# A change to a kernel

A Trainium2 kernel in Tile. Each change is traced through the code before it is run; then its result is given, and at the end why.

## The inputs

The reference program's inputs, by name, type and shape:

~~~text
L0_attn_hidden_states: float32 [8, 512, 256]
L0_attn_attention_mask: float32 [4, 256]
L0_attn_rel_embeddings: float32 [128, 256]
L0_attn_Wq: float32 [256, 256]
L0_attn_bq: float32 [256]
L0_attn_Wk: float32 [256, 256]
L0_attn_bk: float32 [256]
L0_attn_Wv: float32 [256, 256]
L0_attn_bv: float32 [256]
L0_attn_Wo: float32 [256, 256]
L0_attn_bo: float32 [256]
L0_attn_ln_scale: float32 [256]
L0_attn_ln_bias: float32 [256]
L0_ffn_W1: float32 [1024, 256]
L0_ffn_b1: float32 [1024]
L0_ffn_W2: float32 [256, 1024]
L0_ffn_b2: float32 [256]
L0_ffn_scale: float32 []
L1_attn_Wqkv: float32 [768, 256]
L1_attn_bqkv: float32 [768]
L1_attn_Wproj: float32 [256, 256]
L1_attn_bproj: float32 [256]
L1_ffn_router_weight: float32 [32, 256]
L1_ffn_router_bias: float32 [32]
L1_ffn_gate_w: float32 [32, 128, 256]
L1_ffn_up_w: float32 [32, 128, 256]
L1_ffn_down_w: float32 [32, 256, 128]
L1_ffn_shared_gate_w: float32 [256, 256]
L1_ffn_shared_up_w: float32 [256, 256]
L1_ffn_shared_down_w: float32 [256, 256]
~~~

## The kernel

This version passes the check below. Parts that the changes do not touch are left out, as marked.

~~~python
# ... lines 1 to 6 stand in the diff
from concourse import mybir
from concourse._compat import with_exitstack
from concourse.masks import make_identity
F32 = mybir.dt.float32
I32 = mybir.dt.int32
U32 = mybir.dt.uint32
AF = mybir.ActivationFunctionType
ALU = mybir.AluOpType
AX = mybir.AxisListType
PSUM = bass.MemoryType.PSUM
DRAM = bass.MemoryType.DRAM
P = 128
B, S, H = 8, 512, 256
NT = S // P
NK = H // P
NH, HD = 16, 16
NG = 4
NC = NG // 2
W = 256
WIN = 3 * P
NSHIFT = 4
AHEAD = 5
SCALE = 1.0 / float(np.sqrt(np.float32(48.0)))
FF = 1024
NF = FF // P
NE = 32
TOPK = 4
# ... lines 34 to 37 left out
NS = NTOK * TOPK // P + NE
TILES = 8
ROW = 264
def _batch_norm_stats(nc, pool, tiles, eps, mhalf):
    n = len(tiles)
    mv = pool.tile([P, n, 2], F32, tag=f"mv{n}", name="mv")
    for i, t in enumerate(tiles):
# ... lines 45 to 58 left out
        on = self.pattern[self.n % len(self.pattern)]
# ... lines 60 to 64 left out
def _transpose_rows(nc, psum, evac, outT, tiles, ident):
    n = len(tiles)
    for k in range(NK):
        pt = psum.tile([P, S], F32, tag="misc", name="pt")
        for i, t in enumerate(tiles):
            nc.tensor.transpose(pt[:, i * P : (i + 1) * P], t[:, k * P : (k + 1) * P], ident)
        evac(outT[:, k, :], pt[:, : n * P])
def _l0_attention(nc, tc, a, x, ident, mhalf, carry, prefetch):
    with ExitStack() as ctx:
# ... lines 74 to 78 left out
        ps_t = pool("a_pst", 2, space=PSUM)
# ... lines 80 to 90 left out
        xnT = carry.tile([P, NK, S], F32, tag="xnT0", name="xnT")
        def load(b):
            nc.sync.dma_start(x[b], a["x"][b].rearrange("(t p) c -> p t c", p=P))
        def misc(name):
            if now < 0:
                return ps_t.tile([P, S], F32, tag="pst", name=name)
            return ps_m.tile([P, S], F32, tag="misc", name=name)
        def busy(n, w):
            idle = misc("idle")
            for _ in range(n):
                nc.tensor.matmul(idle, w[:, :P], w[:, :S], start=True, stop=True)
        def turn(b, k):
            pt = misc("pt")
            for t in range(NT):
                nc.tensor.transpose(pt[:, t * P : (t + 1) * P], xns[b % 3][:, t, k * P : (k + 1) * P], ident)
            evac(xnT[:, k, :], pt)
        now = -1
        shift = [dram.tile([4 * P, 2 * W], F32, tag=f"shift{n}", name=f"shift{n}") for n in range(NSHIFT)]
        sm, rows = {}, {}
        vs = [wp.tile([P, NT, 2, NH // 2, 2 * HD], F32, tag=f"v{n}", name=f"v{n}") for n in range(2)]
        winc, cleared = [None] * (2 * NT), list(vs)
        for p in range(2):
            for i, width in ((0, S + 2 * P), (1, S + 3 * P)):
                w = wp.tile([P, 2, width], F32, tag=f"winc{i}{p}", name="winc")
                cleared.append(w)
                winc[2 * i + p], winc[2 * (NT - 1 - i) + p] = w[:, :, :S], w[:, :, width - S :]
        def values(b, t):
            pv = misc("pv")
            for k in range(NK):
                nc.tensor.matmul(
                    pv[:, :H], xnT[:, k, t * P : (t + 1) * P], wv[:, k, :], start=k == 0, stop=k == NK - 1
                )
            by_head = lambda w: w.rearrange("p (h d) -> p h d", d=HD)
            for o in range(2):
                s = slice(o * H // 2, (o + 1) * H // 2)
                nc.vector.tensor_tensor(
                    vs[b % 2][:, t, o, :, HD * o : HD * o + HD], by_head(pv[:, s]), by_head(rows["bv"][:, s]), ALU.add
                )
# ... lines 129 to 144 stand in the diff
                for m in (n, n + 1):
                    nc.scalar.activation(sm[b, g][m], pqs[n], AF.Identity, bias=bias[:, m, g : g + 1], scale=scale)
            return [partial(half, wq, 0, -SCALE), partial(half, wk, 2, 1.0)]
        first = projection(0, 0)
        with tc.tile_pool(name="a_pos", bufs=1) as pp:
            b_rows = {n: pp.tile([P, NH, 32], F32, tag=n, name=n) for n in ("bq", "bk")}
            relT = pp.tile([P, NK, P], F32, tag="relT", name="relT")
            oh = pp.tile([P, 2, W], F32, tag="oh", name="oh")
            tail = pp.tile([P, 2], F32, tag="tail", name="tail")
            nc.sync.dma_start(wk.rearrange("p k h e -> p k (h e)"), a["wk_pad"].rearrange("(k p) m -> p k m", p=P))
            nc.sync.dma_start(relT, a["relT"].rearrange("(k p) m -> p k m", p=P))
            nc.scalar.dma_start(b_rows["bk"].rearrange("p h e -> p (h e)"), a["bk_pad"].partition_broadcast(P))
            nc.sync.dma_start(wq.rearrange("p k h e -> p k (h e)"), a["wq_pad"].rearrange("(k p) m -> p k m", p=P))
            nc.scalar.dma_start(b_rows["bq"].rearrange("p h e -> p (h e)"), a["bq_pad"].partition_broadcast(P))
            nc.sync.dma_start(oh, a["onehot"].rearrange("t p w -> p t w"))
            nc.scalar.dma_start(tail, a["tail"])
            nc.sync.dma_start(wv, a["wv"].rearrange("(k p) m -> p k m", p=P))
            for name in ("bv", "bo", "ln_scale", "ln_bias"):
                rows[name] = (wp if name == "bv" else carry).tile([P, H], F32, tag=name, name=name)
            nc.sync.dma_start(rows["bv"], a["bv"].partition_broadcast(P))
            aside = wp.tile([P, 2, P], F32, tag="aside", name="aside")
            nc.sync.dma_start(aside[:, 0, :], a["later"])
            nc.sync.dma_start(aside[:, 1, :], a["earlier"])
            zeros = pp.tile([P, 8 * W], F32, tag="zeros", name="zeros")
# ... lines 169 to 172 left out
            for name in ("bo", "ln_scale", "ln_bias"):
                nc.sync.dma_start(rows[name], a[name].partition_broadcast(P))
            for b in range(1, 5):
                load(b)
            def normalized(pool, b):
                stats = []
                def measure(t):
                    stats.append(_batch_norm_stats(nc, pool, [x[b][:, i, :] for i in (t, t + 1)], 1e-5, mhalf))
# ... lines 181 to 183 left out
                return [partial(f, t) for f in (measure, norm) for t in (0, 2)]
            ready = normalized(pp, 0)
            measure, norm = ready[:2], ready[2:]
            def position_keys(lhsT, out):
                ps = misc("pk_ps")
# ... lines 189 to 196 left out
            def products():
                for (w, name), e0 in (((wq, "bq"), HD), ((wk, "bk"), HD + 2)):
                    for n, f in enumerate(ends):
                        e = e0 + n
                        for part in (w[:, 0], w[:, 1], b_rows[name]):
                            prod = pp.tile([P, NH, HD], F32, tag="prod", name="prod", bufs=4)
                            nc.gpsimd.tensor_tensor(prod, part[:, :, :HD], f, ALU.mult)
                            nc.vector.tensor_reduce(
                                part[:, :, e : e + 1].rearrange("p h e -> p (h e)"), prod, AX.X, ALU.add
                            )
                            yield
            pb = ps_m.tile([P, S], F32, tag="misc", name="pb")
            def bias_columns(n, name, e):
# ... lines 210 to 212 left out
                for g in range(NG):
                    c = NG * n + g
                    nc.tensor.matmul(
                        pb[:, c : c + 1],
                        row[:, 4 * g : 4 * g + 4, :].rearrange("p h e -> p (h e)"),
                        ident[:, 0:1],
# ... lines 219 to 221 left out
            with tc.manual_schedule():
# ... lines 223 to 227 left out
                for n, c in enumerate((P - 1, 0)):
                    f = pp.tile([P, NH, HD], F32, tag=f"end{n}", name=f"end{n}")
                    position_keys(lambda k: relT[:, k, c : c + 1].to_broadcast([P, P]), f)
                    ends.append(f)
# ... lines 232 to 235 left out
                next(some)
                measure[1]()
                next(some)
                norm[1]()
                for g in range(NG):
                    for t, dst in ((0, posc), (1, posp)):
                        pe = ps_a.tile([P, S], F32, tag="psa", name="pe")
                        nc.tensor.matmul(
                            pe[:, :W], pk[:, 4 * g : 4 * g + 4, :].rearrange("p h e -> p (h e)"), oh[:, t, :], start=True, stop=True
                        )
                        nc.scalar.mul(dst[:, g, :], pe[:, :W], (1.0, -SCALE)[t])
                for t, dst in ((0, posc), (1, posp)):
                    nc.vector.tensor_copy(
                        dst[:, :, W - 1], tail[:, t : t + 1].to_broadcast([P, NG])
                    )
                for _ in range(3):
                    next(some)
                turn(0, 0)
                turn(0, 1)
                values(0, 0)
                values(0, 1)
                bias_columns(0, "bq", HD + 2)
                bias_columns(1, "bq", HD + 3)
                for _ in some:
# ... lines 260 to 269 stand in the diff
                for w in cleared[3:]:
                    nc.vector.memset(w, 0.0)
        sb = pool("a_sb", 2)
        ctx_ps = ps_c.tile([P, S], F32, tag="ctx", name="ctx_ps")
        def near(i):
            lo, hi = max(0, i - 1), min(NT, i + 2)
            return lo, hi, (lo - i + 1) * P, (hi - i + 1) * P
        steps = [(b, g, i, p) for b in range(B) for g in range(NG) for i in range(NT) for p in range(2)]
        wins, totals = {}, {}
        reads, adds = [], []
# ... lines 280 to 289 stand in the diff
            b, g, i, p = steps[u]
            s = sm[b, g]
            pas = [ps_a.tile([P, S], F32, tag="psa", name="pa") for j in range(2)]
            for t, (src, pos) in enumerate(((s[0], posc), (s[2], posp))):
                for pa, rs in zip(pas, heads(p)):
                    nc.tensor.matmul(
                        pa[:, t * W : (t + 1) * W], src[rs, i * P : (i + 1) * P], pos[rs, g, :], start=True, stop=True
                    )
                if t == 0 and between is not None:
                    between()
            st = sb.tile([P, 4, W], F32, tag="strip", name="strip", bufs=3)
            for j in range(2):
                nc.scalar.copy(st[:, 2 * j : 2 * j + 2, :].rearrange("p t w -> p (t w)"), pas[j])
            own = sb.tile([P, 2, 2, P], F32, tag="own", name="own", bufs=3)
            nc.gpsimd.tensor_tensor(
                own,
                aside.unsqueeze(2).to_broadcast([P, 2, 2, P]),
                st[:, :, W - 1 : W].rearrange("p (j t) o -> p t j o", t=2).to_broadcast([P, 2, 2, P]),
                ALU.mult,
            )
            d = shift[u % NSHIFT]
            nc.sync.dma_start(
                bass.AP(d.tensor, d.offset + P + 1, [[2 * W, P], [2 * W * P, 4], [1, W - 1]]), st[:, :, : W - 1]
            )
# ... lines 314 to 322 left out
                            d.offset + t * 2 * W * P + P + c0,
                            [[2 * W - 1, P], [4 * W * P, 2], [1, c1 - c0]],
                        ),
                    )
            def add():
                for t, dst in ((1, wk_[:, :, P : 2 * P]), (0, wc[:, :, i * P : (i + 1) * P])):
                    nc.gpsimd.tensor_tensor(dst, dst, own[:, t], ALU.add)
            reads.append(read)
            adds.append(add)
            if len(reads) > 1:
                reads.pop(0)()
            if len(adds) > 2:
                adds.pop(0)()
            wins[u] = wc, wk_
        def products(n):
            b, g, i, p = steps[n]
            s = sm[b, g]
            scs = [ps_s.tile([P, S], F32, tag="pss", name="sc") for j in range(2)]
            cut = i * P
            def part(side_, c0, c1):
                for sc, rs in zip(scs, heads(p)):
                    nc.tensor.matmul(
                        sc[:, c0:c1], s[side_][rs, cut : cut + P], s[2 + side_][rs, c0:c1], start=c0 == 0, stop=False,
                        skip_group_check=True,
# ... lines 347 to 365 stand in the diff
            low = sb.tile([P, 1], F32, tag="low", name="low", bufs=6)
            nc.vector.tensor_tensor_reduce(e, sc, wins[n][0][:, j, :], 1.0, -LOW, ALU.add, ALU.min, low)
            r = 2 * p + j
# ... lines 369 to 385 stand in the diff
            for m in range(2 * part, 2 * part + 2):
                for r, et in enumerate(ets):
                    nc.tensor.matmul(
                        ctx_ps[32 * r : 32 * r + 32, i * P : (i + 1) * P],
                        vs[b % 2][:, m, g % 2, g // 2 * 4 + r, :],
                        et[:, :, m, :],
                        start=m == 0 and i == 0 and not odd,
                        stop=m == NT - 1 and odd,
                        skip_group_check=True,
                    )
            if part == 0 or i < NT - 1 or not odd:
                return
            c = carry.tile([P, S], F32, tag="cn", name="cn", bufs=2)
            nc.scalar.copy(c, ctx_ps)
            rec = sb.tile([P, NT, 8], F32, tag="rec", name="rec")
            nc.vector.reciprocal(rec, totals.pop((b, g // 2)))
            wide = sb.tile([P, NT, P], F32, tag="wide", name="wide", bufs=1)
            nc.gpsimd.tensor_copy(
                wide.rearrange("p i (r e) -> p i r e", e=HD), rec.unsqueeze(3).to_broadcast([P, NT, 8, HD])
            )
            quotients[b].append(partial(divide, b, c, wide))
        def divide(b, c, wide):
            spread = ps_m.tile([P, S], F32, tag="misc", name="spread")
            for i in range(NT):
                nc.tensor.transpose(spread[:, i * P : (i + 1) * P], wide[:, i, :], ident)
            nc.vector.tensor_tensor(c, c, spread, ALU.mult)
            cns[b].append(c)
        def finish(b):
            xn = xns[b % 3]
            stats = []
            def out(t, bank, pool):
                po = bank("po")
                for g in range(NC):
                    nc.tensor.matmul(
                        po[:, :H], cns[b][g][:, t * P : (t + 1) * P], wo[:, g, :], start=g == 0, stop=g == NC - 1
                    )
                nc.vector.tensor_tensor(xn[:, t, :], xn[:, t, :], po[:, :H], ALU.add)
                nc.gpsimd.tensor_tensor(xn[:, t, :], xn[:, t, :], rows["bo"], ALU.add)
            def measure(t, bank, pool):
                stats.append(_batch_norm_stats(nc, pool, [xn[:, i, :] for i in (t, t + 1)], 1e-7, mhalf))
            def norm(first, bank, pool):
                for t in (first, first + 1):
                    _normalize(nc, xn[:, t, :], xn[:, t, :], *stats[first // 2], t - first)
                    nc.gpsimd.tensor_tensor(xn[:, t, :], xn[:, t, :], rows["ln_scale"], ALU.mult)
                    nc.gpsimd.tensor_tensor(xn[:, t, :], xn[:, t, :], rows["ln_bias"], ALU.add)
                    nc.gpsimd.tensor_tensor(x[b][:, t, :], x[b][:, t, :], xn[:, t, :], ALU.add)
            return [*[partial(out, t) for t in range(NT)], *[partial(f, t) for f in (measure, norm) for t in (0, 2)]]
        plan, quotients = {}, {b: deque() for b in range(B)}
        def slot(steps, fs):
            for n, f in zip(steps, fs):
                plan.setdefault(n, []).append(f)
# ... lines 437 to 456 stand in the diff
                    load(3 + u)
                if u < AHEAD - 1:
                    busy(1, posc[:, 0:2].rearrange("p g w -> p (g w)"))
            es, ets = None, deque()
            for now in range(len(steps) + 3):
                n = now
                if n < len(steps):
                    b, g, i, p = steps[n]
                    if (i, p) == (0, 0):
                        if g % 2 == 0:
                            totals[b, g // 2] = sb.tile([P, NT, 8], F32, tag="totals", name="totals", bufs=2)
                    scs, parts = products(n)
                    parts.pop(0)()
                    more = parts.pop() if parts else None
                    if n + AHEAD < len(steps):
                        strips(n + AHEAD, more)
                    else:
                        if more is not None:
                            more()
# ... lines 476 to 488 stand in the diff
                    weigh(n - 3, four, 0)
                elif n % 2 == 0 and n >= 4:
                    weigh(n - 4, four, 1)
                for f in plan.pop(n, ()):
                    f()
                for f in prefetch.get(n - len(steps), ()):
                    f(misc, sb)
            for n in sorted(plan):
                for f in plan[n]:
                    f()
    return rest
class _FFN:
    def __init__(self, nc, tc, a, x, ident, mhalf, carry, dram, rows):
        self.nc, self.tc, self.a, self.x, self.ident, self.mhalf = nc, tc, a, x, ident, mhalf
        self.carry, self.rows = carry, rows
        self.evac = _Evacuate(nc)
        self.b1 = carry.tile([P, NF], F32, tag="b1", name="b1")
        self.b2 = carry.tile([P, H], F32, tag="b2", name="b2")
        self.scale = carry.tile([P, 1], F32, tag="scale", name="scale")
        self.token_rows = [dram.tile([16, H], F32, tag=f"token_rows{n}", name=f"token_rows{n}") for n in range(2)]
        self.xn, self.xnT, self.stats, self.w = {}, {}, {}, {}
    def constants(self, *_):
        nc, a = self.nc, self.a
# ... lines 512 to 514 left out
    def load(self, *_):
# ... lines 516 to 518 left out
    def load2(self, *_):
# ... lines 520 to 522 left out
    def prefetch(self):
        return {
            -200: [self.constants],
            -12: [self.load],
            -8: [partial(self.measure, 0)],
            -6: [partial(self.norm, 0)],
            -5: [partial(self.turn, 0, 0)],
            -4: [partial(self.turn, 0, 1)],
# ... lines 531 to 533 left out
    def measure(self, b, bank, pool):
# ... lines 535 to 537 left out
    def norm(self, b, bank, pool):
# ... lines 539 to 544 left out
    def even_rows(self, b, half, pool, tag):
        even = pool.tile([P, 4, H], F32, tag=tag, name="even")
        rows = self.token_rows[b % 2].rearrange("(i two) c -> two i c", two=2)[0]
        self.nc.sync.dma_start(even, rows[4 * half : 4 * half + 4].partition_broadcast(P))
        return even
    def spread_first(self, *_):
        self.first = self.even_rows(0, 0, self.carry, "xn2")
    def spread(self, b, pool):
        even = [self.even_rows(b, 0, pool, "even0") if b else self.first, self.even_rows(b, 1, pool, "even1")]
# ... lines 554 to 556 left out
    def turn(self, b, k, bank, pool):
        nc = self.nc
        if k == 0:
            self.xnT[b] = (pool if b else self.carry).tile([P, NK, S], F32, tag="xnT" if b else "xnT0", name="xnT")
        xnT = self.xnT[b]
        pt = bank("pt")
        for t in range(NT):
            nc.tensor.transpose(pt[:, t * P : (t + 1) * P], self.xn[b][:, t, k * P : (k + 1) * P], self.ident)
        self.evac(xnT[:, k, :], pt)
        if k == NK - 1:
            self.odd = self.carry.tile([P, NK, 8], F32, tag="odd", name="odd", bufs=2)
            nc.vector.tensor_scalar(self.odd, xnT[:, :, 2:17:2], self.scale, None, ALU.mult)
    def fold(self, b, n):
        nc = self.nc
        even, w1, w2 = self.w[b]
        for i in range(4):
            if n < 2:
                cols = slice(i * H, (i + 1) * H)
# ... lines 575 to 587 left out
    def run(self, rest, after):
        nc, tc, x, rows = self.nc, self.tc, self.x, self.rows
        with ExitStack() as ctx:
# ... lines 591 to 597 left out
            def bank(name):
                return ps_m.tile([P, S], F32, tag="misc", name=name)
            empty = wp.tile([P, ROW], F32, tag="empty", name="empty")
            spare = wp.tile([P, NS], I32, tag="spare", name="spare")
            def hidden(b, f):
                ph = ps_h.tile([P, S], F32, tag="psh", name="ph")
                for k in range(NK):
                    nc.tensor.matmul(
                        ph, self.w[b][1][:, k, f * P : (f + 1) * P], self.xnT[b][:, k, :], start=k == 0, stop=k == NK - 1
# ... lines 607 to 615 left out
            def fill(n):
                part = slice(n * NS // B, (n + 1) * NS // B)
                to = rows.rearrange("(s p) c -> p s c", p=P)[:, part]
                filled.append(nc.sync.dma_start(to, empty.unsqueeze(1).to_broadcast([P, NS // B, ROW])))
            def number():
                with nc.allow_non_contiguous_dma(reason="a column of rows"):
                    filled.append(
                        nc.sync.dma_start(
                            rows.rearrange("(s p) c -> p s c", p=P)[:, :, H : H + 1].bitcast(I32), spare.unsqueeze(2)
                        )
                    )
            with tc.manual_schedule():
# ... lines 628 to 632 left out
                for b in range(B):
                    hT = sb.tile([P, NF, S], F32, tag="hT", name="hT")
                    for f in range(NF):
                        hidden(b, f)
                        if rest:
                            rest.pop(0)(bank, sb)
# ... lines 639 to 641 left out
                        if b == B - 1:
                            if f == 0:
                                number()
                            elif f == 2:
                                after.measure(0)
                            elif f == 3:
                                after.shift(0)
                            elif f == 4:
                                after.norm(0)
                            continue
                        if f == 0:
                            self.measure(b + 1, bank, sb)
                        elif f == 2:
                            self.norm(b + 1, bank, sb)
# ... lines 656 to 659 left out
                        elif f in (4, 5):
                            self.turn(b + 1, f - 4, bank, sb)
# ... lines 662 to 665 left out
                    if b == 2:
                        after.load()
# ... lines 668 to 671 left out
class _L1Inputs:
# ... lines 673 to 694 left out
    def norm(self, u):
        rstd, shift = self.stats.pop(u)
        xl = self.xl[u] = self.wp.tile([P, NT, H], F32, tag="xl", name="xl")
        for t, rows in enumerate(_halves(self.x, u)):
            self.nc.scalar.activation(
                xl[:, t, :], rows, AF.Identity, bias=shift[:, t : t + 1], scale=rstd[:, t : t + 1]
            )
class _Recorded:
    def __init__(self, engine):
        self.engine, self.last = engine, None
    def __getattr__(self, name):
        def call(*args, **kw):
            self.last = getattr(self.engine, name)(*args, **kw)
            return self.last
        return call
def _l1(nc, tc, a, x, out, ident, mhalf, rows, results, filled, inputs, early):
    U = B
    seen = lambda u: 4 if u % 4 < 2 else 8
    with ExitStack() as ctx:
        pool = lambda name, bufs, **kw: ctx.enter_context(tc.tile_pool(name=name, bufs=bufs, **kw))
        routing, attention = ExitStack(), ExitStack()
        wp = routing.enter_context(tc.tile_pool(name="m_w", bufs=1, side="right"))
        sb = routing.enter_context(tc.tile_pool(name="m_sb", bufs=2, side="right"))
# ... lines 718 to 721 left out
        ps_o = routing.enter_context(tc.tile_pool(name="m_pso", bufs=1, space=PSUM))
# ... lines 723 to 726 left out
        for half in range(2):
            s = slice(half * P, (half + 1) * P)
# ... lines 729 to 734 left out
            shared.append((gate, up, down))
# ... lines 736 to 744 left out
        rb, before, earlier, pages = (consts[n] for n in ("router_bias", "before", "earlier", "pages"))
# ... lines 746 to 758 left out
        scattered = {"rows": [], "results": []}
        def after(ins, others):
            info = mybir.DependencyInfo(mybir.DependencyClass.Sync, mybir.DependencyReason.DATA)
            for o in others:
                tc.add_manual_dep(ins.ins, o.ins.name, info, reason="rows of DRAM")
        def scatter(group, to, index, source, last):
            ins = nc.gpsimd.indirect_dma_start(
                to, bass.IndirectOffsetOnAxis(ap=index, axis=0), source, None, bounds_check=last
            )
            tc.declare_no_dep(ins.ins, group=group, reason="rows are distinct")
            tc.add_to_no_dep_group(group, ins.ins)
            if group == "results":
                tc.declare_no_dep(ins.ins, group="gathers", reason="rows gathered are finished")
            if group == "rows":
                after(ins, filled)
            scattered[group].append(ins)
            return ins
        waiting = deque()
        def pace(free=False):
            for _ in range(min(2, len(waiting))):
                ins = waiting.popleft()()
                if not free:
                    after(ins, [vec.last])
        def busy(n, behind=()):
            idle = quick("idle")
            for _ in range(n):
                ins = nc.tensor.matmul(idle, inputs.wqkv[:, 0, :P], inputs.wqkv[:, 1, :S], start=True, stop=True)
                if behind:
                    after(ins, behind)
# ... lines 788 to 793 left out
        prods, sums, sc, softs, values, turned = {}, {}, {}, {}, {}, {}
# ... lines 795 to 802 left out
        def turn1(u, c):
# ... lines 804 to 806 left out
            for t in range(NT):
                nc.tensor.transpose(pt[:, t * P : (t + 1) * P], inputs.xl[u][:, t, c * P : (c + 1) * P], ident)
            nc.scalar.copy(xlT[u][:, c, :], pt)
        def project(u, c):
            to, tag, bufs = ((q, "q", 3), (k, "k", 6))[c // NK]
            if c % NK == 0:
                to[u] = ap.tile([P, NK, S], F32, tag=tag, name=tag, bufs=bufs)
            pq = quick("pq")
            for i in range(NK):
                nc.tensor.matmul(
                    pq, inputs.wqkv[:, i, c * P : (c + 1) * P], xlT[u][:, i, :], start=i == 0, stop=i == NK - 1
                )
            nc.scalar.activation(to[u][:, c % NK, :], pq, AF.Identity, bias=inputs.bcol[:, c : c + 1])
# ... lines 820 to 857 left out
        def scored(u, g):
            if g == 0:
                sc[u] = ap.tile([P, 8, NT * NH], F32, tag="sc", name="sc")
            pt = quick("pts")
            for t in range(NT):
                nc.tensor.transpose(pt[:, t * P : (t + 1) * P], sums[u, g][:, t * P : (t + 1) * P], ident)
            nc.scalar.copy(
                sc[u][:, 4 * g : 4 * g + 4, :].rearrange("p j (t h) -> p t j h", h=NH),
                pt.rearrange("p (t j e) -> p t j e", t=NT, e=32)[:, :, :, :NH],
            )
        def softmax1(u):
            s = sc[u][:, : seen(u), :]
# ... lines 870 to 873 left out
        def softmax2(u):
            s = sc[u][:, : seen(u), :]
# ... lines 876 to 879 left out
        def weighted(u, m):
            n, r = of_row(u, m)
            values[u, m] = w = ap.tile([P, NT, H], F32, tag="value", name="value", bufs=3)
            vec.tensor_tensor(
# ... lines 884 to 886 left out
                sc[u][:, m, :].rearrange("p (r c) -> p r c", r=2).unsqueeze(3).to_broadcast([P, 2, 2 * NH, HD]),
                ALU.mult,
            )
        def gathered(u, m):
            if m == 0:
                turned[u] = [ps_o.tile([P, S], F32, tag=f"pso{c}", name=f"ao{c}") for c in range(NK)]
            w, last = values.pop((u, m)), m == seen(u) - 1
            for c, ps in enumerate(turned[u]):
                for t in range(NT):
                    nc.tensor.matmul(
                        ps[:, t * P : (t + 1) * P],
                        w[:, t, c * P : (c + 1) * P],
                        ident,
                        start=m == 0 and t == 0,
                        stop=last,
# ... lines 902 to 904 left out
            if last:
                aoT = ap.tile([P, NK, S], F32, tag="aoT", name="aoT")
                for c, ps in enumerate(turned[u]):
                    nc.scalar.copy(aoT[:, c, :], ps)
                turned[u] = aoT
# ... lines 910 to 916 left out
        def projected(u, r):
            po = slow("po")
            for j in range(2):
                t = 2 * r + j
                for c in range(NK):
                    nc.tensor.matmul(
                        po[:, j * H : (j + 1) * H],
                        turned[u][:, c, t * P : (t + 1) * P],
# ... lines 925 to 933 left out
        def norm2(u):
# ... lines 935 to 938 left out
            for t, part in enumerate(_halves(x, u)):
                nc.scalar.activation(
                    xn[u][:, t, :], part, AF.Identity, bias=shift[:, t : t + 1], scale=rstd[:, t : t + 1]
                )
        def copied(u, i):
            nc.scalar.copy(pay[:, :, i, :H], xn[u])
        def turn2(u):
            xT[u] = (sb if u + 1 < U else keep).tile([P, NK, S], F32, tag="xT", name="xT", bufs=1)
            for c in range(NK):
                pt = quick("pt2")
                for t in range(NT):
                    nc.tensor.transpose(pt[:, t * P : (t + 1) * P], xn[u][:, t, c * P : (c + 1) * P], ident)
# ... lines 951 to 962 left out
        def route(u):
# ... lines 964 to 972 left out
            other = grp.unsqueeze(2).to_broadcast([P, NT, 4, 4])
            mine = grp.unsqueeze(3).to_broadcast([P, NT, 4, 4])
            over = sb.tile([P, NT, 4, 4], F32, tag="over", name="over", bufs=1)
            same = sb.tile([P, NT, 4, 4], F32, tag="same", name="same", bufs=1)
            vec.tensor_tensor(over, other, mine, ALU.is_gt)
            vec.tensor_tensor(same, other, mine, ALU.is_equal)
# ... lines 979 to 988 left out
            yield
# ... lines 990 to 1016 left out
        def count(u):
            ps = slow("pc")
            nc.tensor.matmul(ps[:NE, :1], past[:, NT * (u + 1), :], ones[:, :1], start=True, stop=True)
            yield
            whole = sb.tile([NE, 1], I32, tag="whole", name="whole")
            vec.tensor_scalar(whole, ps[:NE, :1], float(P - 1), None, ALU.add)
            vec.tensor_scalar(whole, whole, -P, None, ALU.bitwise_and)
            vec.tensor_copy(room[:, u + 1 : u + 2], whole)
            more = sb.tile([NE, 1], F32, tag="more", name="more")
            vec.tensor_tensor(more, room[:, u + 1 : u + 2], room[:, u : u + 1], ALU.subtract)
            mores[u] = more
        def take(u):
# ... lines 1029 to 1032 left out
            yield
# ... lines 1034 to 1042 left out
        def send(u):
            (sel, w, share), tab = chosen.pop(u), tabs.pop(u)
# ... lines 1045 to 1047 left out
            for i in range(4):
                nc.tensor.matmul(by[:, i, :], tab[:, i : i + 1].to_broadcast([NE, P]), ident[:NE, :NE], start=True, stop=True)
            nc.tensor.matmul(pk, earlier, sel, start=True, stop=False)
            nc.tensor.matmul(pk, ones, past[:, NT * u : NT * u + NT, :], start=False, stop=True)
            yield
# ... lines 1053 to 1065 left out
            slot = sb.tile([P, NT, TOPK], I32, tag="slot", name="slot")
            vec.tensor_scalar(slot, top[:, :, :TOPK], 1.0, None, ALU.subtract)
# ... lines 1068 to 1077 left out
            vec.scalar_tensor_tensor(
                pay[:, :, :, H + 1], weight, ROUTE_SCALE, share.unsqueeze(2).to_broadcast([P, NT, TOPK]), ALU.mult, ALU.mult
            )
            vec.tensor_copy(pay[:, :, :, H].bitcast(I32), dest[:, NT * u : NT * u + NT, :])
            for t in range(NT):
                for i in range(TOPK):
                    waiting.append(
                        partial(scatter, "rows", rows, slot[:, t, i : i + 1].bitcast(U32), pay[:, t, i, :], NS * P - 1)
                    )
        def hidden(u, half):
            gate, up, _ = shared[half]
# ... lines 1089 to 1101 left out
        def add_shared(u, r):
# ... lines 1103 to 1113 left out
            yield
            two = two_tiles(u, r).rearrange("p t c -> p (t c)")
            vec.tensor_tensor(two, two, po, ALU.add)
        def experts():
# ... lines 1118 to 1127 left out
            for c, width in enumerate((P, NS - P)):
                nc.tensor.matmul(
                    ps[:, c * P : c * P + width],
                    index[:, c : c + 1].to_broadcast([P, P]),
                    ident[:, :width],
# ... lines 1133 to 1138 left out
        def at(time, f, *args):
            events.append((time, len(events), partial(f, *args)))
        def hop(f, *args, first, then):
            made = []
            def begin():
                made.append(f(*args))
                next(made[0])
            at(first, begin)
            at(then, lambda: next(made[0], None))
        def prepare(u, t):
            for c in range(NK):
                at(t + 0.6 * c, turn1, u, c)
            for c in range(2 * NK):
                at(t + 1.6 + 1.9 * c + (17 if c >= NK and t > 0 else 0), project, u, c)
# ... lines 1153 to 1184 left out
        def routed(u, t, n):
# ... lines 1186 to 1194 left out
            if u + 2 == U:
                late_shared.append(u)
# ... lines 1197 to 1202 left out
            hop(count, u, first=t + 23.4 + late / 2, then=t + 25.0 + late)
            if u + 2 != U:
                at(t + (30.9 if rear else 19.6 if n == 8 else 18.9), gated, u, 0)
            hop(take, u, first=t + 26.0 + late, then=t + 27.8 + late)
            if u + 2 != U:
                at(t + (31.5 if rear else 29.5 + late), gated, u, 1)
            for i in range(TOPK):
                at(t + 24.6 + late + 1.1 * i, copied, u, i)
            hop(send, u, first=t + 28.0 + late, then=t + 30.5 + late * 1.8)
            for r in range(2 if u + 2 != U else 0):
                hop(add_shared, u, r, first=t + 32.6 + late + r, then=t + 36.5 + late * 2 + 0.7 * r)
# ... lines 1214 to 1240 left out
        with tc.manual_schedule():
            for _, _, f in events:
# ... lines 1243 to 1246 left out
            for u in late_shared:
# ... lines 1248 to 1250 left out
                for r in range(2):
                    for _ in add_shared(u, r):
                        pass
            for ins in scattered["rows"][-5::2]:
                busy(2, [ins])
# ... lines 1256 to 1258 left out
        ps_t = pool("m_pst", 2, space=PSUM)
        ps_e = pool("m_pse", 2, space=PSUM)
        ps_y = pool("m_psy", 2, space=PSUM)
        def fetch(s):
            r = tp.tile([P, ROW], F32, tag="r", name="r", bufs=TILES + 3)
            ins = nc.sync.dma_start(r, rows[s * P : (s + 1) * P, :])
            after(ins, scattered["rows"][-16:])
            return r
        def numbers(s):
            _, found = nc.values_load_multi_w_load_instructions(
# ... lines 1269 to 1272 left out
                skip_runtime_bounds_check_because="all but the bits of an expert's number are masked out",
            )
            return dict(enumerate(found, s))
        def spread(r):
            pt = ps_r.tile([P, S], F32, tag="psr", name="ptr")
            for k in range(NK):
                nc.tensor.transpose(pt[:, k * P : (k + 1) * P], r[:, k * P : (k + 1) * P], ident)
# ... lines 1280 to 1293 left out
        def turned_hidden(hid):
            pt = ps_t.tile([P, S], F32, tag="pst", name="pth")
            nc.tensor.transpose(pt[:, :P], hid, ident)
# ... lines 1297 to 1306 left out
        def gather(u, t, sent):
# ... lines 1308 to 1310 left out
            ins = nc.sync.dma_start(
# ... lines 1312 to 1314 left out
            tc.declare_no_dep(ins.ins, group="results", reason="its results are those sent")
            tc.add_to_no_dep_group("gathers", ins.ins)
            after(ins, sent)
        def add(b, t, part):
            w = z[b, t]
            if part == 0:
                nc.vector.tensor_tensor(w[:, :2, :], w[:, :2, :], w[:, 2:, :], ALU.add)
            else:
                to = _halves(x, b)[t]
                nc.vector.tensor_tensor(to, to, w[:, part - 1, :], ALU.add)
# ... lines 1325 to 1332 left out
        def finish(b, s):
            sent = scattered["results"][-16:]
            for t in range(NT):
                beside.setdefault(s + 3 + 3 * t, []).append(partial(gather, b, t, sent))
                for part in range(3):
                    beside.setdefault(s + 8 + 3 * t + part, []).append(partial(add, b, t, part))
            for r in range(2):
                beside.setdefault(s + 22 + r, []).append(partial(put, b, (r,)))
        with tc.manual_schedule():
            tiles, which, rTs, made, hidTs = {}, {}, {}, {}, {}
            weights = lambda s: store[:, bass.ds(which[s], 1), :].rearrange("p e c -> p (e c)")
            for s in range(TILES):
                tiles[s] = fetch(s)
            for s in range(-3, NS):
# ... lines 1347 to 1350 left out
                if 0 <= s + 2 < NS:
                    if (s + 2) % 8 == 0:
                        which.update(numbers(s + 2))
                    made[s + 2] = expert_hidden(weights(s + 2), rTs.pop(s + 2))
                if 0 <= s + 1 < NS:
                    hidTs[s + 1] = turned_hidden(made.pop(s + 1))
                if s < 0:
                    continue
                result(weights(s), tiles.pop(s), hidTs.pop(s))
# ... lines 1360 to 1369 left out
            for t in range(NT):
                for part in range(3):
                    add(B - 1, t, part)
                put(B - 1, t)
@with_exitstack
def decoder_kernel(ctx: ExitStack, tc: tile.TileContext, a: dict, out: bass.AP):
    nc = tc.nc
    keep = ctx.enter_context(tc.tile_pool(name="keep", bufs=1))
    x = []
    for b in range(B):
        x.append(keep.tile([P, NT, H], F32, tag=f"x{b}", name=f"x{b}"))
    nc.scalar.dma_start(x[0], a["x"][0].rearrange("(t p) c -> p t c", p=P))
    ident = keep.tile([P, P], F32, tag="ident", name="ident")
    make_identity(nc, ident)
    mhalf = keep.tile([P, 8], F32, tag="mhalf", name="mhalf")
    nc.gpsimd.memset(mhalf, -0.5)
    dram = ctx.enter_context(tc.tile_pool(name="sorted", bufs=1, space=DRAM))
    rows = dram.tile([NS * P, ROW], F32, tag="rows", name="rows")
    results = dram.tile([(NTOK * TOPK + NS * P), H], F32, tag="results", name="results")
    with ExitStack() as carried:
        carry = carried.enter_context(tc.tile_pool(name="carry", bufs=1))
        ffn = _FFN(nc, tc, a, x, ident, mhalf, carry, dram, rows)
        rest = _l0_attention(nc, tc, a, x, ident, mhalf, carry, ffn.prefetch())
        with tc.tile_pool(name="early", bufs=1, side="right") as early:
# ... lines 1394 to 1396 left out
            _l1(nc, tc, a, x, out, ident, mhalf, rows, results, filled, inputs, early)
# ... lines 1398 to 1402 left out
def _constants():
    onehot = np.zeros((2, P, W), np.float32)
    j = np.arange(W - 1)
    for t, r in enumerate((127 - j, j - 127)):
# ... lines 1407 to 1417 left out
    tiles = np.arange(NB).reshape(B // 2, 2, 2, 2).transpose(2, 0, 1, 3).reshape(NB)
    before = (i[None, :] < i[:, None]).astype(np.float32).reshape(16)
# ... lines 1420 to 1438 left out
def _experts(gate, up, down):
    first = np.concatenate([gate, up], axis=1).transpose(0, 2, 1).reshape(NE, NK, P, H).transpose(0, 2, 1, 3)
    return np.concatenate([first.reshape(NE, P, NK * H), down.transpose(0, 2, 1)], axis=2)
# ... lines 1442 to 1472 left out
def kernel(**inputs):
    import concourse.bacc as bacc
    from concourse.bass_utils import run_bass_kernel_spmd
# ... lines 1476 to 1486 left out
~~~

## The check

Each version is built for the chip and then run in the instruction-level simulator with its race detector on. The run must end, and the outputs must be finite and agree with the reference within bounds. A version can fail by a data race, a semaphore race, a deadlock, NaN or inf, wrong values, a read of memory that it has not written, or a refusal by the build. The simulator fills memory that was never written with NaN and refuses most reads of bytes that still belong to an earlier tile. Tile gives a tile its slot at its first write; tiles of one tag take their slots in the order in which the code first writes them, while other ready work may be reordered; a deadlock over slots is found when the kernel is built.

## Change 1, to the kernel above

~~~diff
--- before.py
+++ after.py
@@ -1,6 +1,7 @@
 from collections import deque
 from contextlib import ExitStack
 from functools import partial
+from itertools import zip_longest
 import numpy as np
 import concourse.bass as bass
 import concourse.tile as tile
@@ -129,16 +130,16 @@
         def projection(b, g):
             pqs = {}
             def half(w, n, scale, part):
-                if part == 0:
-                    pq = pqs[n] = misc("pq")
-                    for k in range(NK):
-                        nc.tensor.matmul(
-                            pq,
-                            w[:, k, 4 * g : 4 * g + 4, :].rearrange("p h e -> p (h e)"),
-                            xnT[:, k, :],
-                            start=k == 0,
-                            stop=k == NK - 1,
-                        )
+                if part < NK:
+                    if part == 0:
+                        pqs[n] = misc("pq")
+                    nc.tensor.matmul(
+                        pqs[n],
+                        w[:, part, 4 * g : 4 * g + 4, :].rearrange("p h e -> p (h e)"),
+                        xnT[:, part, :],
+                        start=part == 0,
+                        stop=part == NK - 1,
+                    )
                     return
                 if n == 0:
                     sm[b, g] = [sb.tile([P, S], F32, tag=f"sm{m}", name=f"sm{m}") for m in range(4)]
@@ -260,10 +261,12 @@
                     pass
                 values(0, 2)
                 values(0, 3)
-                first[0](0)
+                for k in range(NK):
+                    first[0](k)
                 bias_columns(2, "bk", HD)
                 bias_columns(3, "bk", HD + 1)
-                first[1](0)
+                for k in range(NK):
+                    first[1](k)
                 flat = bias.rearrange("p n g -> p (n g)")
                 nc.vector.tensor_scalar(flat[:, : 2 * NG], pb[:, : 2 * NG], -SCALE, None, ALU.mult)
                 nc.vector.tensor_copy(flat[:, 2 * NG :], pb[:, 2 * NG : 4 * NG])
@@ -280,10 +283,10 @@
         cns = {b: [] for b in range(B)}
         rest = []
         def project(b, g):
-            def whole(f):
-                f(0)
-                f(1)
-            return [partial(whole, f) for f in projection(b, g)]
+            def last(f):
+                f(NK - 1)
+                f(NK)
+            return [part for f in projection(b, g) for part in (partial(f, 0), partial(last, f))]
         def heads(p):
             return [slice(32 * r, 32 * r + 32) for r in (2 * p, 2 * p + 1)]
         def strips(u, between=None):
@@ -347,19 +350,51 @@
                     )
             parts = [partial(part, side_, c0, c1) for side_, c0, c1 in ((0, 0, cut), (1, cut, S)) if c0 < c1]
             return scs, parts
-        def near_keys(n, j, sc):
+        def after(ins, others):
+            info = mybir.DependencyInfo(mybir.DependencyClass.Sync, mybir.DependencyReason.DATA)
+            for o in others:
+                tc.add_manual_dep(ins.ins, o.ins.name, info, reason="rows of the array share a bank")
+        def near_keys(n, j, sc, f):
             i = steps[n][2]
+            rs = slice(64 * f, 64 * f + 64)
             lo, hi, c0, c1 = near(i)
             for m in range(lo, hi):
-                nc.tensor.matmul(
-                    sc[:, m * P : (m + 1) * P],
-                    wins[n + 2 * (m - i)][1][:, j, (i - m + 1) * P : (i - m + 2) * P],
-                    ident,
+                yield nc.tensor.matmul(
+                    sc[:, m * P + 64 * f : m * P + 64 * f + 64],
+                    wins[n + 2 * (m - i)][1][rs, j, (i - m + 1) * P : (i - m + 2) * P],
+                    ident[rs, rs],
                     start=False,
                     stop=m == hi - 1,
                     is_transpose=True,
                     skip_group_check=True,
                 )
+        def turned(j, e, bank, f):
+            rs = slice(64 * f, 64 * f + 64)
+            for m in range(NT):
+                c = (j * NT + m) * 64
+                yield nc.tensor.transpose(bank[:, c : c + 64], e[rs, m * P : (m + 1) * P], ident[rs, rs])
+        def transposes(n, scs, es):
+            banks = [ps_t.tile([P, S], F32, tag="pst", name="et_ps") for _ in range(2)] if es else []
+            done = {}
+            for j, f in ((0, 1), (1, 0), (0, 0), (1, 1)):
+                mine = near_keys(n, j, scs[j], f) if scs else iter(())
+                k = int(j == f)
+                other = turned(k, es[k], banks[1 - f], 1 - f) if es else iter(())
+                first = True
+                for ins, _ in zip_longest(mine, other):
+                    if ins is None:
+                        continue
+                    if first and j in done:
+                        after(ins, [done[j]])
+                    first, last = False, ins
+                if scs:
+                    done[j] = last
+            return banks
+        def copied(banks):
+            et = sb.tile([P, 2, 2, NT, 64], F32, tag="et", name="et", bufs=4)
+            for f, bank in enumerate(banks):
+                nc.vector.tensor_copy(et[:, f].rearrange("p j m q -> p (j m q)"), bank)
+            return [et[:, :, j] for j in range(2)]
         def weights(n, j, sc):
             b, g, i, p = steps[n]
             e = sb.tile([P, S], F32, tag="e", name="e", bufs=4)
@@ -369,17 +404,6 @@
             r = 2 * r + g % 2
             nc.scalar.activation(e, e, AF.Exp, bias=low, scale=-1.0, accum_out=totals[b, g // 2][:, i, r : r + 1])
             return e
-        def turned(es):
-            banks = [ps_t.tile([P, S], F32, tag="pst", name="et_ps") for _ in range(2)]
-            for j, e in enumerate(es):
-                for m in range(NT):
-                    for f, bank in enumerate(banks):
-                        rs, c = slice(64 * f, 64 * f + 64), (j * NT + m) * 64
-                        nc.tensor.transpose(bank[:, c : c + 64], e[rs, m * P : (m + 1) * P], ident[rs, rs])
-            et = sb.tile([P, 2, 2, NT, 64], F32, tag="et", name="et", bufs=4)
-            for f, bank in enumerate(banks):
-                nc.vector.tensor_copy(et[:, f].rearrange("p j m q -> p (j m q)"), bank)
-            return [et[:, :, j] for j in range(2)]
         def weigh(n, ets, part):
             b, g, i, _ = steps[n]
             odd = g % 2 == 1
@@ -437,20 +461,20 @@
         for b in range(B):
             n = 8 * NG * b
             for g in range(1, NG):
-                slot((n + 8 * g - 8, n + 8 * g - 7), project(b, g))
+                slot([max(n + 8 * g - 9 + m, 0) for m in range(4)], project(b, g))
             slot((n + 21, n + 35), [lambda b=b: quotients[b].popleft()()] * 2)
             done = finish(b)
             if b + 1 == B:
                 rest.extend(done)
                 continue
-            slot((n + 36, n + 37, n + 38, n + 39, n + 40, n + 41, n + 48, n + 49), [partial(f, misc, sb) for f in done])
-            slot((n + 24, n + 25), project(b + 1, 0))
-            slot(range(n + 26, n + 30), [partial(values, b + 1, t) for t in range(NT)])
-            slot((n + 20, n + 22), [partial(turn, b + 1, k) for k in range(NK)])
+            slot((n + 36, n + 37, n + 38, n + 43, n + 40, n + 47, n + 48, n + 49), [partial(f, misc, sb) for f in done])
+            slot(range(n + 23, n + 27), project(b + 1, 0))
+            slot(range(n + 27, n + 31), [partial(values, b + 1, t) for t in range(NT)])
+            slot((n + 19, n + 20), [partial(turn, b + 1, k) for k in range(NK)])
             slot((n - 8, n - 7, n, n + 1) if b else (0, 1, 8, 9), normalized(sb, b + 1))
         with tc.manual_schedule():
             for f in first:
-                f(1)
+                f(NK)
             for u in range(AHEAD):
                 strips(u)
                 if u >= 2:
@@ -476,13 +500,13 @@
                         for todo in (reads, adds):
                             if todo:
                                 todo.pop(0)()
-                    new = []
-                    for j in range(2):
-                        near_keys(n, j, scs[j])
-                        new.append(weights(n, j, scs[j]))
+                else:
+                    scs = None
                 if n <= len(steps):
+                    banks = transposes(n, scs, es)
+                    new = [weights(n, j, sc) for j, sc in enumerate(scs or ())]
                     if es:
-                        ets.extend(turned(es))
+                        ets.extend(copied(banks))
                     es = new
                 if n % 2 and len(ets) >= 4:
                     four = [ets.popleft() for _ in range(4)]
~~~

### Trace

1. The hunks in order.
- Import of `zip_longest`.
- `half`: one matmul per call for `part < NK`; `pqs[n] = misc("pq")` at part 0; `part == NK` evacuates.
- Prologue: `first[0](k)`, `first[1](k)` for k = 0, 1.
- `project`: four parts, q0, last(q), k0, last(k), so a "misc" PSUM tile lives across two steps.
- `near_keys`, `turned` become generators on 64-row halves; new `after`, `transposes`, `copied`; touches `scs` (pss), `banks` (pst), `et`.
- The old `turned` is removed.
- The plan slots move for `project`, `done`, `values`, `turn`.
- `f(NK)` for `first`; the main loop calls `transposes`, `weights`, `copied`.

2. Prologue. With `now = -1`, `misc` draws on ps_t (2 bufs). `pqs[0]` and `pqs[2]` are held until `f(NK)`, with `start` at k=0 and `stop` at k=1, exactly the matmuls of the old loop. The printed `busy` call comes after both evacuations. Two tiles fit two slots.

3. Does another "misc" tile get its first write while a `pq` is open? The bufs count of ps_m stands in lines left out, so the test assumes one slot. Let n = 32b.
- Projection steps: g=1 is n-1..n+2, g=2 is n+7..n+10, g=3 is n+15..n+18, next batch g=0 is n+23..n+26. For b=0, g=1 the steps are 0,0,1,2.
- Open intervals (a call at the end of one step, closed at the end of the next): q at -1→0, 7→8, 15→16, 23→24; k at 1→2, 9→10, 17→18, 25→26.
- Other misc users, relative to n: `turn` at 19, 20; `divide` at 21 and 35 (3 of the next batch); `values` at 27..30; `out` t0..t3 of the previous batch at 36, 37, 38, 43, that is 4, 5, 6, 11.
- None shares a step with an open interval: step 3 follows the close at 2, step 11 follows 10, step 19 follows 18, step 27 follows 26.
- The entries at 40, 47, 48, 49 (8, 15, 16, 17) are measure, measure, norm, norm, whose printed lines never call `bank`.
- The FFN `turn` prefetches at 256-5 = 251 and 252 are 27 and 28 of batch 7, which has no projection after step 242.
A single slot therefore suffices, and no foreign `start=True` clears a `pq` bank.

4. `finish` order. `done` is out0..3, measure(0), measure(2), norm(0), norm(2). measure(0) at 40 reads tiles 0, 1 (written at 36, 37). measure(2) at 47 reads tiles 2, 3 (38, 43). `stats` is appended at 40 then 47, so `stats[first // 2]` matches. `out` needs both `cns[b]`: the divides run at 21 and 35, and the second quotient comes from `weigh` part 1 of step 30, at now = 34. Writes to `xns[b % 3]` by `normalized(b+3)` begin no earlier than step 56, after the norm at 49.

5. The single `xnT` tile. `turn(b+1, 0)` at 19 overwrites `xnT[:, 0]`. The last reader for batch b is last(k) of g=3 at step 18. New readers: q0 at 23, `values` at 27..30, g=1 at 31..34, all after `turn(b+1, 1)` at 20. `turn` reads `xns[(b+1) % 3]`, normalised by step n+1 (step 9 for b=0). `values(b+1)` writes `vs[(b+1) % 2]`, last read by batch b-1 at about n+2. Every reader sees its own batch.

6. Is `sm[b, g]` written before its first read? `strips(u)` for u = n+8g is traced at step n+8g-5. `s[0]`, `s[1]` are written at n+8g-8; `s[2]`, `s[3]` at the end of step n+8g-6, one step earlier than the read. For b=0, g=1: k closes at 2 and `strips(8)` runs at 3. Next batch g=0: closes at 26, `strips(32)` at 27. With 2 bufs, the slot of `sm[g]` comes from `sm[g-2]`, last read by `products` at n+8g-9, before the write at n+8g-8.

7. The arithmetic of `near_keys`. The old transpose set out[r, c] = in[c, r] for c in 0..127. The new input is `[rs, j, 128 columns]`, shape [64, 128], with `ident[rs, rs]` [64, 64]; the output is [128, 64] at columns `m*P + 64f`. Together f=0 and f=1 cover the same block. Both operands start at partition 64f and the output at partition 0, which fits the Trainium skill, TensorE: Matmul & The Clock Gate, where the tile row comes from the operands' start partition and the column from the output's. `start=False` adds onto bits set by `part`, whose first matmul (`c0 == 0`) clears the bank and whose two parts write columns 0..512 on all 128 partitions. `stop` is now set twice per bank; `skip_group_check=True` stands on each, and the Trainium skill, PSUM — Partial Sum Buffer, states that the last-matmul flag has no effect.

8. Row tiles sharing a bank. The same PSUM page warns that two TensorE writes from different row tiles into one bank collide without synchronisation. The four rounds:
- (0,1): `scs[0]` rows 64-127; k=0, `banks[0]` rows 0-63.
- (1,0): `scs[1]` rows 0-63; k=0, `banks[1]` rows 64-127.
- (0,0): `scs[0]` rows 0-63; k=1, `banks[1]` rows 64-127.
- (1,1): `scs[1]` rows 64-127; k=1, `banks[0]` rows 0-63.
`banks[f]` only ever gets row half f, and both `es[0]` (columns 0..255) and `es[1]` (256..511), so `copied` reads a fully written bank in the old layout. `scs[0]` switches half in round 3 and `scs[1]` in round 4. There `j in done` holds and `after(ins, [done[j]])` puts a Sync edge on the last write of the other half. Matmuls complete in program order, so that edge covers the earlier ones; later ones of the round are issued behind the waiting one.

9. Neighbours of round 1. `part` writes `scs[0]` from rows 0-31 (p=0) or 64-95 (p=1), and `scs[1]` from rows 32-63 or 96-127. Rounds 1 and 2 follow with 64-row tiles and no manual edge. Each output, such as `sc[:, m*P+64 : m*P+128]`, overlaps bytes that `part` wrote, so a write-after-write edge exists on the tile. The measured collision concerns row tiles of one tiling mode, and these are 32-row and 64-row modes; on a mode switch the Trainium skill does not say. This remains a possible conflict, not a shown one.

10. Loop edges. `zip_longest(mine, other)` drains both: `mine` yields 2 (i=0, 3) or 3, `other` yields 4, and `None` entries are skipped. At n=0, `es` is None, so `banks = []` and only `mine` runs. At n=256, `scs` is None, `other` alone runs, `last` is never read, `new = []`. At n>256 the block is skipped. `after` takes an earlier instruction as the wait target, as the `_l1` helper does, so no cycle forms.

11. pst slots. `banks` of step n are first written in rounds 1 and 2; the previous pair is freed by `copied` of step n-1, which on VectorE follows `weights(n-1)`, itself dependent only on earlier work. `es` is read before `weights(n)` takes new `e` slots (4 bufs). No wait points backwards, and no space grows.

12. Weighing. Steps 3 to 8, 10 and 11 close on printed lines. Step 9 leaves a possible bank conflict. The riskiest new access is the switch of row half on `scs[j]`, closed by `after(ins, [done[j]])`. The forecast is that this version passes, with a PSUM race as the next most likely outcome.

Verdict before the run: it passes the check (chance of passing: 72 in 100).

### Result

The version failed with a data race.

~~~text
PsumBankConflict: PSUM bank conflict (core 0): PE WRITE(sc_455) and the earlier PE WRITE(sc_455) both use PSUM bank 2, partitions 0-31, and nothing orders them: the earlier instruction is PE instruction #85 and engine PE is only synchronized with PE instructions through #77. PSUM collision: two Tensor Engine matmuls from different row tiles (stationary operands at SBUF partitions 64 and 0, tiling mode 64x128) write the same PSUM bank quadrant (partitions 0-127 and 0-127) without ordering. The PE array runs different row tiles of one tiling mode concurrently; on trn2 this is NRT error 1004 (PSUM_COLLISION) at 4 or more fp32 columns per matmul and silently wrong sums at 1-2 columns.
Prior Instruction I-477 :  PE Matmult wait:S[DMAHW1_49]>=80 out=[dt.float32@sc_455_set+192:[[512, 128], [1, 64]]] in=[dt.float32@ident_67_set+8256:[[128, 64], [1, 64]], dt.float32@winp_408_set+49152:[[768, 64], [1, 128]]] start_tensor_calc=False stop_tensor_calc=True is_transpose=True tile_size=(64, 128) tile_position=(64, 0) 
Current Instruction I-480 :  PE Matmult out=[dt.float32@sc_455_set:[[512, 128], [1, 64]]] in=[dt.float32@ident_67_set:[[128, 64], [1, 64]], dt.float32@winp_376_set+128:[[768, 64], [1, 128]]] start_tensor_calc=False stop_tensor_calc=False is_transpose=True tile_size=(64, 128) tile_position=(0, 0) 
~~~

## Trying a fix

The message sets PE WRITE I-477 (row tile 64, `sc_455` from column 192) against I-480 (row tile 0, column 0), both in mode 64x128. At n = 0 these are the last write of round (0, 1), m = 1, and the first of round (0, 0), m = 0. `after(ins, [done[j]])` ran for I-480, yet I-480 shows no wait and PE is synchronized only through #77, short of #85. So the manual Sync edge between two TensorE instructions left queue order alone, contrary to step 8. The fault is `done[j] = last`; round (1, 1) repeats it on `scs[1]`. A repair must make TensorE wait for completion. A VectorE read of the earlier half's last written column, with the later half behind it, does so for both `j` and keeps the half-row interleaving.

~~~diff
--- before.py
+++ after.py
@@ -387,7 +387,9 @@
                     if first and j in done:
                         after(ins, [done[j]])
-                    first, last = False, ins
-                if scs:
-                    done[j] = last
+                    first = False
+                if scs and j not in done:
+                    c = near(steps[n][2])[1] * P - P + 64 * f
+                    landed = sb.tile([P, 1], F32, tag="low", name="landed", bufs=6)
+                    done[j] = nc.vector.tensor_copy(landed, scs[j][:, c : c + 1])
             return banks
         def copied(banks):
~~~

The copy waits for the earlier half's last write, and the later half's first matmul waits for the copy, so semaphores order both row tiles on each `scs[j]`. The copied column is already written. `landed` shares tag `low`: its six slots now serve four tiles a step, each reusing one from an earlier step, so space does not grow and no wait points forward. The remaining risk is another bank conflict behind the first, or an objection to reading the bank between its two halves. Chance of passing: 77 in 100.

The patched version passed the check.

The run confirms that a VectorE read between the halves orders them on both `scs[j]`, and that the added tiles under tag `low` fit; the patched version was not run on a chip. The patch cures the fault and keeps the pairing of opposite row halves inside each round: in each step with scores, TensorE waits for a copy before round (0, 0) and before round (1, 1). "A repair must make TensorE wait" is too strong: one 128-row tile, as before the change, needs no such wait.

## Why change 1 failed

The Trainium skill, PSUM — Partial Sum Buffer, lets different row tiles share a bank only when software synchronises them; disjoint columns do not help, and Tile gives two TensorE writes queue order only. Before the change, `near_keys` wrote each `scs[j]` from one 128-row tile, and `turned` gave each row half its own bank.

A chip is exposed too: 64 fp32 columns exceed the 4 at which an overlap raises error 1004 (not run).

The trace in hindsight. Step 8 found the pair and closed it wrongly: "`after(ins, [done[j]])` puts a Sync edge on the last write of the other half". It assumed that an edge between two TensorE instructions becomes a semaphore wait. The code showed both ends to be `nc.tensor.matmul` into one `scs[j]` tile. No printed `after` call in `_l1`, which step 10 leaned on, joins two matmuls. Step 12 repeated the closure. In the patched version `done[j]` is a VectorE copy, so the edge crosses engines.

Step 9's "a write-after-write edge exists on the tile" likewise gives no wait on TensorE. Its 32-row to 64-row pair is still in the patched version, which the check accepts; that shows nothing of a chip on a mode switch. The slot counts of steps 3, 5 and 6 hold.

To carry over. When matmuls or transposes from different row tiles of one tiling mode write one PSUM bank and quadrant, check that a wait for the earlier one's completion, for example through another engine, or an explicit drain stands between them, or give each row tile its own PSUM tile. A manual dependency between two TensorE matmuls or transposes does not count as a wait.
